# First version of the whole GNN layer: layer norm and projection, edge grouping by destination window, in-chunk merging of equal sources by matmul, and accumulating scatter into four tables, with hand-written semaphores

A Trainium2 kernel in raw Bass, reviewed for correctness before it was run.

## The reference

~~~python
import numpy as np
import jax
import jax.numpy as jnp
def _softmax(x, axis=-1):
    return jax.nn.softmax(x, axis=axis)
def _gelu(x):
    return jax.nn.gelu(x, approximate=True)
def _silu(x):
    return jax.nn.silu(x)
def _sigmoid(x):
    return jax.nn.sigmoid(x)
def _layernorm(x, axis=-1, eps=1e-05):
    m = jnp.mean(x, axis=axis, keepdims=True)
    v = jnp.var(x, axis=axis, keepdims=True)
    return (x - m) / jnp.sqrt(v + eps)
def _scatter_add(tgt, idx, src, axis=0):
    return tgt.at[idx].add(src)
def _segment_sum(src, seg, n):
    return jax.ops.segment_sum(src, seg, n)
kernel_name = 'mk_gnn_preln_d1_gnn_r8_34202f'
def setup_inputs(seed: int=0):
    np.random.seed(seed)
    _w = jnp.asarray
    def _rec_inputs():
        import jax
        import jax.numpy as jnp
        _gk = jax.random.key(seed)
        x = -0.000202 + 1 * jax.random.normal(jax.random.fold_in(_gk, 1), (6250, 128), jnp.float32)
        _s = jax.random.randint(jax.random.fold_in(_gk, 2), (100000,), 0, 6250, jnp.int32)
        _d = jax.random.randint(jax.random.fold_in(_gk, 3), (100000,), 0, 6250, jnp.int32)
        _loop = jnp.arange(6250, dtype=jnp.int32)
        src = jnp.concatenate([_s, _d, _loop])
        dst = jnp.concatenate([_d, _s, _loop])
        _o = jnp.argsort(dst, stable=True)
        src = src[_o]
        dst = dst[_o]
        edge_attr_32 = 0.000103221 + 1.00003 * jax.random.normal(jax.random.fold_in(_gk, 12), (206250, 32), jnp.float32)
        edge_weight = jax.random.uniform(jax.random.fold_in(_gk, 13), (206250,), jnp.float32, 0.0, 1)
        return (x, src, dst, edge_attr_32, edge_weight)
    x, src, dst, edge_attr_32, edge_weight = _rec_inputs()
    def _L0_gnn_setup():
        import jax, jax.numpy as jnp
        import numpy as np
        N_NODES = 6250
        N_EDGES = 200000
        IN_CH = 128
        EDGE_DIM = 32
        OUT_CH = 128
        key = jax.random.key(seed)
        ks = jax.random.split(key, 6)
        x = jax.random.normal(ks[0], (N_NODES, IN_CH), dtype=jnp.float32)
        row = jax.random.randint(ks[1], (N_EDGES,), 0, N_NODES, dtype=jnp.int32)
        col = jax.random.randint(ks[2], (N_EDGES,), 0, N_NODES, dtype=jnp.int32)
        norm = jax.random.uniform(ks[3], (N_EDGES,), dtype=jnp.float32)
        edge_attr = jax.random.normal(ks[4], (N_EDGES, EDGE_DIM), dtype=jnp.float32)
        fan = IN_CH + EDGE_DIM + OUT_CH
        std = jnp.sqrt(6.0 / fan)
        W = jax.random.uniform(ks[5], (IN_CH + EDGE_DIM, OUT_CH), dtype=jnp.float32, minval=-std, maxval=std)
        b = jnp.zeros((OUT_CH,), dtype=jnp.float32)
        return {'x': x, 'row': row, 'col': col, 'norm': norm, 'edge_attr': edge_attr, 'W': W, 'b': b}
    _L0_gnn_all = _L0_gnn_setup()
    _L0_gnn_in = {k: v for k, v in _L0_gnn_all.items() if k in ('W', 'b')}
    del _L0_gnn_all
    return {'x': x, 'src': src, 'dst': dst, 'edge_attr_32': edge_attr_32, 'edge_weight': edge_weight, 'L0_gnn_W': _L0_gnn_in['W'], 'L0_gnn_b': _L0_gnn_in['b']}
def reference(x, src, dst, edge_attr_32, edge_weight, L0_gnn_W, L0_gnn_b):
    import jax
    import jax.numpy as jnp
    def _L0_gnn_ref(x, row, col, norm, edge_attr, W, b):
        import jax, jax.numpy as jnp
        import numpy as np
        N_NODES = 6250
        N_EDGES = 200000
        IN_CH = 128
        EDGE_DIM = 32
        OUT_CH = 128
        msg_x = norm[:, None] * x[col]
        agg = jax.ops.segment_sum(msg_x, row, num_segments=N_NODES)
        msg_e = norm[:, None] * edge_attr
        agg_e = jax.ops.segment_sum(msg_e, row, num_segments=N_NODES)
        out = jnp.concatenate([agg, agg_e], axis=1)
        return out @ W + b
    h = jnp.maximum(_layernorm(x, axis=-1), 0.0)
    x = x + _L0_gnn_ref(h, src, dst, edge_weight, edge_attr_32, L0_gnn_W, L0_gnn_b)
    return x
_drawn_inputs = setup_inputs
def setup_inputs(seed=0):
    import zlib
    import numpy as np
    out = dict(_drawn_inputs(seed))
    spreads = {'L0_gnn_b': (0.0, 0.541)}
    factors = {}
    for name, (base, spread) in spreads.items():
        noise = np.random.default_rng([zlib.crc32(name.encode()), seed]).standard_normal(out[name].shape)
        drawn = base * np.exp(spread * noise) if base else spread * noise
        out[name] = jnp.asarray(drawn.astype(out[name].dtype))
    for name, factor in factors.items():
        out[name] = (out[name] * factor).astype(out[name].dtype)
    return out
~~~

## The kernel

A first version; none has passed the check yet.

The kernel normalises and projects the node features once. It then walks the edges, sorted by `dst`, in groups of 1536, each group needing only a 95-row window of projected rows. For each 128-edge chunk, matmuls expand the messages and sum those that share a source, and a power-of-two column marks the first edge of each source so that only its row is scattered. Indirect accumulating DMAs add the rows into four DRAM tables, which are summed at the end. The five engines form a software pipeline over chunk triples, ordered by explicit semaphores.

~~~python
from contextlib import ExitStack
import concourse.bass as bass
from concourse import mybir
ALU = mybir.AluOpType
ACT = mybir.ActivationFunctionType
AX = mybir.AxisListType
F32 = mybir.dt.float32
BF16 = mybir.dt.bfloat16
I32 = mybir.dt.int32
P = 128
TRIPLE = 3
CHUNKS = 12
TRIPLES = CHUNKS // TRIPLE
GROUP = CHUNKS * P
SLOTS = 3
TURN = SLOTS * TRIPLES
TABLES = 4
ROWS_RING = 6
LAG = 2
START = 8
NEVER = 8192
def gnn_kernel(nc, x, src, dst, edge_attr, edge_weight, W, b, out):
    N, F = x.shape
    E, D = edge_attr.shape
    WIN = P - D - 1
    ONE = WIN
    NG = -(-E // (GROUP * SLOTS)) * SLOTS
    TURNS = NG // SLOTS
    PAD = NG * GROUP - E
    TAIL = E - GROUP
    FULL = (NG - 1) * GROUP
    NT = -(-N // P)
    NF = N // P
    NR = N - NF * P
    QUAD = 4
    QUADS = -(-NT // QUAD)
    WINDOWS = -(-N // WIN)
    G_ROWS = (NT + 1) * P
    G_ALL = -(-(N + WINDOWS * WIN) // P) * P
    C1 = F + 1
    assert F == P and D == 32 and 0 <= PAD < GROUP and CHUNKS * SLOTS % TABLES == 0 and TURN % ROWS_RING == 0
    tables = [nc.dram_tensor(f"table{r}", (N, F), F32).ap() for r in range(TABLES)]
    g_dram = nc.dram_tensor("g_rows", (G_ALL, F), F32).ap()
    w_dram = nc.dram_tensor("weights_padded", (NG * GROUP,), F32).ap()
    hl_dram = nc.dram_tensor("src_high_low", (2, NG * GROUP), BF16).ap()
    ends_dram = nc.dram_tensor("group_ends", (2, 2 * NG), I32).ap()
    ctx = ExitStack()
    with ctx:
        def sb(name, shape, dt):
            return ctx.enter_context(nc.sbuf_tensor(name, shape, dt))
        def bank(name):
            return ctx.enter_context(nc.psum_tensor(name, [P, 512], F32))
        def sem(name):
            return ctx.enter_context(nc.semaphore(name))
        ident = sb("ident", [P, P], F32)
        ones2 = sb("ones2", [2, P], BF16)
        slot_no = sb("slot_no", [P, WIN], I32)
        slot_nof = sb("slot_nof", [P, WIN], F32)
        power_i = sb("power_i", [P, 1], I32)
        power = power_i[:].bitcast(F32)
        limit = sb("limit", [P, 1], F32)
        part_no = sb("part_no", [P, 1], I32)
        one_row = sb("one_row", [P, 1], F32)
        ramp_i = sb("ramp_i", [1, WINDOWS], I32)
        live = sb("live", [P, 1], F32)
        x_sb = sb("x_sb", [P, NT, F], F32)
        xb_sb = sb("xb_sb", [P, NT, F], F32)
        b_sb = sb("b_sb", [P, F], F32)
        wx_sb = sb("wx_sb", [F, F], F32)
        stats = sb("stats", [P, NT, 6], F32)
        mv = sb("mv", [P, NT, 2], F32)
        var_eps = sb("var_eps", [P, NT], F32)
        sigma = sb("sigma", [P, NT], F32)
        rstd = sb("rstd", [P, NT], F32)
        h_sb = sb("h_sb", [P, NT, F], F32)
        hT_sb = sb("hT_sb", [P, 2, QUAD, P], F32)
        g_sb = sb("g_sb", [P, NT + 1, F], F32)
        zeros = sb("zeros", [P, N // 2], F32)
        src_all = sb("src_all", [P, NG * CHUNKS], I32)
        high_i = sb("high_i", [P, NG * CHUNKS], I32)
        high = sb("high", [P, NG * CHUNKS], BF16)
        low = sb("low", [P, NG * CHUNKS], BF16)
        HALF = GROUP // 2
        DP = 2 * NG // 3
        dst_all = sb("dst_all", [DP, 3, HALF], I32)
        ends = sb("ends", [DP, 2, 3], I32)
        ends_row = sb("ends_row", [1, 2, NG, 2], I32)
        ends_bc = sb("ends_bc", [P, NG, 2], I32)
        row_min = sb("row_min", [1, NG], I32)
        row_max = sb("row_max", [1, NG], I32)
        row_span = sb("row_span", [1, NG], I32)
        widest = sb("widest", [1, 1], F32)
        more = sb("more", [1, WINDOWS], F32)
        more_n = sb("more_n", [1, 1], F32)
        passes_i = sb("passes_i", [1, 1], I32)
        win_base = sb("win_base", [P, NG], F32)
        ea_sb = sb("ea_sb", [P, SLOTS, CHUNKS, D], F32)
        src_sb = sb("src_sb", [P, SLOTS, CHUNKS], I32)
        dst_sb = sb("dst_sb", [P, SLOTS, CHUNKS], I32)
        w_sb = sb("w_sb", [P, SLOTS, CHUNKS], F32)
        hl_sb = sb("hl_sb", [2, SLOTS, GROUP], BF16)
        G_sb = sb("G_sb", [P, SLOTS, C1], F32)
        q_sb = sb("q_sb", [P, SLOTS, CHUNKS], F32)
        X_sb = sb("X_sb", [P, SLOTS, CHUNKS, P], F32)
        S_sb = sb("S_sb", [P, 2, TRIPLE, P], F32)
        M_sb = sb("M_sb", [P, 2, TRIPLE, P], F32)
        rows_sb = sb("rows_sb", [P, ROWS_RING, TRIPLE, C1], F32)
        later = sb("later", [P, ROWS_RING, TRIPLE], F32)
        index = sb("index", [P, ROWS_RING, TRIPLE], I32)
        bc_ps = [bank(f"bc_ps{i}") for i in range(2)]
        M_ps = [bank(f"M_ps{i}") for i in range(2)]
        Y_ps = [bank(f"Y_ps{i}") for i in range(2)]
        x_in = [sem(f"x_in{i}") for i in range(4)]
        w_in = sem("w_in")
        dst_in = sem("dst_in")
        src_in = sem("src_in")
        zeros_set = sem("zeros_set")
        const_set = sem("const_set")
        g_slots_set = sem("g_slots_set")
        x_tail_set = sem("x_tail_set")
        ends_set = sem("ends_set")
        ends_out = sem("ends_out")
        ends_in = sem("ends_in")
        chain = sem("chain")
        passes_set = sem("passes_set")
        hl_set = sem("hl_set")
        hl_out = sem("hl_out")
        w_out = sem("w_out")
        x_bias_set = sem("x_bias_set")
        table_set = [sem(f"table_set{r}") for r in range(TABLES)]
        stat_set = sem("stat_set")
        h_set = sem("h_set")
        sigma_set = sem("sigma_set")
        hT_ready = sem("hT_ready")
        hT_set = sem("hT_set")
        g_ready = sem("g_ready")
        g_set = sem("g_set")
        g_out = sem("g_out")
        group_in = [sem(f"group_in{s}") for s in range(SLOTS)]
        q_set = sem("q_set")
        same_row = sem("same_row")
        same_set = sem("same_set")
        M_ready = sem("M_ready")
        M_set = sem("M_set")
        Y_ready = sem("Y_ready")
        rows_set = sem("rows_set")
        later_set = sem("later_set")
        index_set = sem("index_set")
        sent = sem("sent")
        table_done = [sem(f"table_done{r}") for r in range(TABLES)]
        live_cleared = sem("live_cleared")
        windows_moved = sem("windows_moved")
        added = sem("added")
        sum_in = [sem(f"sum_in{i}") for i in range(2)]
        sum_set = sem("sum_set")
        sum_chain = sem("sum_chain")
        sum_out = [sem(f"sum_out{i}") for i in range(2)]
        def done(t):
            return t + 1 + START
        def all_turns(eng, turn):
            eng.wait_ge(passes_set, 1)
            passes = eng.value_load(passes_i[0:1, 0:1], min_val=1, max_val=WINDOWS)
            turn(0, 0, 0, True)
            with eng.Fori(1, TURNS) as i:
                turn(0, i, i, False)
            with eng.If(passes > 1):
                with eng.Fori(1, passes) as p:
                    with eng.Fori(0, TURNS) as i:
                        turn(p, p * TURNS + i, i, False)
            return passes
        block = ctx.enter_context(nc.Block())
        cuts = [0, 12, 24, 36, NF]
        STEP = 7
        steps = [(t, min(t + STEP, NF)) for t in range(0, NF, STEP)]
        def rows_of(a, t0, t1):
            return a[t0 * P:t1 * P, :].rearrange("(t p) f -> p t f", p=P)
        acc_in = [[x_sb[:, 0:STEP], x_sb[:, STEP:2 * STEP], x_sb[:, 2 * STEP:3 * STEP], x_sb[:, 3 * STEP:4 * STEP]],
                  [h_sb[:, 0:STEP], h_sb[:, STEP:2 * STEP], h_sb[:, 2 * STEP:3 * STEP], h_sb[:, 3 * STEP:4 * STEP]]]
        parts = [(t0, t1, P) for t0, t1 in steps] + [(NF, NF + 1, NR)]
        def final_loads(sp):
            for i, (t0, t1, np_) in enumerate(parts):
                if i >= 2:
                    sp.wait_ge(sum_out[i % 2], 16 * (i // 2))
                for r in range(TABLES):
                    to = acc_in[i % 2][r][0:np_, 0:t1 - t0, :]
                    of = rows_of(tables[r], t0, t1) if np_ == P else tables[r][NF * P:N, :]
                    sp.dma_start(to if np_ == P else to[:, 0, :], of).then_inc(sum_in[i % 2], 16)
        @block.sync
        def _(sp):
            x_tiles = x[0:NF * P, :].rearrange("(t p) f -> p t f", p=P)
            for i in range(4):
                sp.dma_start(x_sb[:, cuts[i]:cuts[i + 1], :], x_tiles[:, cuts[i]:cuts[i + 1], :]).then_inc(x_in[i], 16)
            sp.wait_ge(x_tail_set, 1)
            sp.dma_start(x_sb[0:NR, NF, :], x[NF * P:N, :]).then_inc(x_in[3], 16)
            sp.dma_start(wx_sb[:], W[0:F, :]).then_inc(w_in, 16)
            sp.wait_ge(ends_set, 1)
            for a in range(2):
                sp.dma_start(ends_dram[a, :].rearrange("(p s) -> p s", s=3), ends[:, a, :]).then_inc(ends_out, 16)
            sp.wait_ge(ends_out, 32)
            sp.dma_start(ends_row[:].rearrange("o a g h -> o (a g h)"), ends_dram.rearrange("a g -> (a g)")[None, :]).then_inc(ends_in, 16)
            sp.dma_start(ends_bc[:].rearrange("p g h -> p (g h)"), ends_dram[0, :].partition_broadcast(P)).then_inc(ends_in, 16)
            sp.wait_ge(hl_set, 2)
            for r, part in enumerate((high, low)):
                sp.dma_start(hl_dram[r, :].rearrange("(p c) -> p c", p=P), part[:]).then_inc(hl_out, 16)
            sp.wait_ge(g_slots_set, 1)
            for s in range(SLOTS):
                sp.dma_start(G_sb[WIN + 1:P, s, 0:F], W[F:F + D, :]).then_inc(w_in, 16)
            for i in range(4):
                t0, t1 = cuts[i], cuts[i + 1] if i < 3 else NT + 1
                sp.wait_ge(g_set, min(t1 // QUAD, QUADS))
                sp.dma_start(g_dram[t0 * P:t1 * P, :].rearrange("(t p) f -> p t f", p=P), g_sb[:, t0:t1, :]).then_inc(g_out, 16)
            sp.wait_ge(w_out, 48)
            sp.wait_ge(hl_out, 32)
            sp.wait_ge(g_out, 64)
            def turn(p, n, i, first):
                for s in range(SLOTS):
                    group = i * SLOTS + s
                    whole = n * SLOTS + s
                    if s == SLOTS - 1 and not first:
                        over = (i // (TURNS - 1)) * PAD
                        e0 = nc.s_assert_within(group * GROUP - over, 0, TAIL)
                    else:
                        e0 = group * GROUP
                    sp.wait_ge(index_set, done(whole * TRIPLES - SLOTS * TRIPLES + TRIPLES - 1))
                    sp.dma_start(hl_sb[:, s, :], hl_dram[:, bass.ds(group * GROUP, GROUP)]).then_inc(group_in[s], 16)
                    for to, of in ((src_sb, src), (dst_sb, dst), (w_sb, w_dram)):
                        at = e0 if of is not w_dram else group * GROUP
                        sp.dma_start(to[:, s, :], of[bass.ds(at, GROUP)].rearrange("(p k) -> p k", p=P)).then_inc(group_in[s], 16)
                    sp.dma_start(ea_sb[:, s, :, :], edge_attr[bass.ds(e0, GROUP), :].rearrange("(p k) d -> p k d", p=P)).then_inc(group_in[s], 16)
                    base = sp.value_load(row_min[0:1, bass.ds(group, 1)], min_val=0, max_val=N - 1)
                    sp.dma_start(G_sb[0:WIN, s, 0:F], g_dram[bass.ds(base + p * WIN, WIN), :]).then_inc(group_in[s], 16)
            all_turns(sp, turn)
            sp.wait_ge(added, 1)
            final_loads(sp)
        @block.scalar
        def _(act):
            flat = dst_all[:].rearrange("p s c -> p (s c)")
            row = 3 * HALF
            most = 80
            act.dma_start(flat[0:most, :], dst[0:most * row].rearrange("(p c) -> p c", c=row)).then_inc(dst_in, 16)
            act.dma_start(flat[most:DP - 1, :], dst[most * row:(DP - 1) * row].rearrange("(p c) -> p c", c=row)).then_inc(dst_in, 16)
            act.dma_start(flat[DP - 1:DP, 0:HALF], dst[None, (DP - 1) * row:FULL]).then_inc(dst_in, 16)
            act.dma_start(flat[DP - 1:DP, HALF:row], dst[None, TAIL:E]).then_inc(dst_in, 16)
            row = NG * CHUNKS
            most = 112
            act.dma_start(src_all[0:most, :], src[0:most * row].rearrange("(p c) -> p c", c=row)).then_inc(src_in, 16)
            act.dma_start(src_all[most:P - 1, :], src[most * row:(P - 1) * row].rearrange("(p c) -> p c", c=row)).then_inc(src_in, 16)
            act.dma_start(src_all[P - 1:P, 0:row - GROUP], src[None, (P - 1) * row:FULL]).then_inc(src_in, 16)
            act.dma_start(src_all[P - 1:P, row - GROUP:row], src[None, TAIL:E]).then_inc(src_in, 16)
            act.dma_start(b_sb[:], b.partition_broadcast(P)).then_inc(w_in, 16)
            act.dma_start(w_dram[0:FULL].rearrange("(p c) -> p c", p=P), edge_weight[0:FULL].rearrange("(p c) -> p c", p=P)).then_inc(w_out, 16)
            act.dma_start(w_dram[None, FULL + PAD:NG * GROUP], edge_weight[None, FULL:E]).then_inc(w_out, 16)
            act.wait_ge(zeros_set, 1)
            act.dma_start(w_dram[None, FULL:FULL + PAD], zeros[0:1, 0:PAD]).then_inc(w_out, 16)
            for r in range(1, TABLES):
                for half in range(2):
                    act.dma_start(tables[r].rearrange("n f -> (n f)").rearrange("(p h c) -> h p c", p=P, h=2)[half], zeros[:]).then_inc(table_set[r], 16)
            act.wait_ge(src_in, 64)
            act.wait_ge(hl_set, 1)
            act.copy(high[:], high_i[:]).then_inc(hl_set, 1)
            for q in range(QUADS):
                n = min(QUAD, NT - q * QUAD)
                act.wait_ge(h_set, q + 1)
                act.sqrt(sigma[:, q * QUAD:q * QUAD + n], var_eps[:, q * QUAD:q * QUAD + n]).then_inc(sigma_set, 1)
                act.wait_ge(hT_ready, q + 1)
                if q >= 2:
                    act.wait_ge(g_ready, q - 1)
                act.copy(hT_sb[:, q % 2, 0:n, :], bc_ps[q % 2][:, 0:n * P].rearrange("p (t c) -> p t c", c=P)).then_inc(hT_set, 1)
            act.wait_ge(x_bias_set, 1)
            act.dma_start(rows_of(tables[0], 0, NF), xb_sb[:, 0:NF, :]).then_inc(table_set[0], 16)
            act.dma_start(tables[0][NF * P:N, :], xb_sb[0:NR, NF, :]).then_inc(table_set[0], 16)
            act.sem_inc(M_set, START)
            act.sem_inc(rows_set, START)
            def copy_M(t, u):
                act.wait_ge(M_ready, done(t))
                act.wait_ge(Y_ready, done(t - 2))
                act.copy(M_sb[:, u % 2].rearrange("p k c -> p (k c)"), M_ps[u % 2][:, 0:TRIPLE * P]).then_inc(M_set, 1)
            def copy_rows(t, u):
                act.wait_ge(Y_ready, done(t))
                act.wait_ge(sent, done(t - ROWS_RING + 2))
                act.copy(rows_sb[:, u % ROWS_RING].rearrange("p k c -> p (k c)"), Y_ps[u % 2][:, 0:TRIPLE * C1]).then_inc(rows_set, 1)
            def turn(p, n, i, first):
                for u in range(TURN):
                    t = n * TURN + u
                    copy_M(t, u)
                    if not (first and u == 0):
                        copy_rows(t - 1, (u - 1) % TURN)
            passes = all_turns(act, turn)
            copy_rows(passes * (TURNS * TURN) - 1, TURN - 1)
            for i, (t0, t1, np_) in enumerate(parts):
                act.wait_ge(sum_set, i + 1)
                of = acc_in[i % 2][0][0:np_, 0:t1 - t0, :]
                to = rows_of(out, t0, t1) if np_ == P else out[NF * P:N, :]
                act.dma_start(to, of if np_ == P else of[:, 0, :]).then_inc(sum_out[i % 2], 16)
            for i in range(2):
                act.wait_ge(sum_out[i], 16 * ((len(parts) + 1 - i) // 2))
        @block.gpsimd
        def _(pool):
            pool.memset(x_sb[:, NF, :], 0.0).then_inc(x_tail_set, 1)
            pool.memset(ident[:], 0.0).then_inc(const_set, 1)
            pool.wait_ge(const_set, 1)
            pool.affine_select(out=ident[:], in_=ident[:], compare_op=ALU.not_equal, fill=1.0, base=0, pattern=[[-1, P]], channel_multiplier=1).then_inc(const_set, 1)
            pool.memset(ones2[:], 1.0).then_inc(const_set, 1)
            pool.iota(slot_no[:], [[1, WIN]], base=0, channel_multiplier=0).then_inc(const_set, 1)
            pool.iota(power_i[:], [[1, 1]], base=(127 + 63) << 23, channel_multiplier=-(1 << 23)).then_inc(const_set, 1)
            pool.iota(part_no[:], [[1, 1]], base=0, channel_multiplier=1).then_inc(const_set, 1)
            pool.iota(ramp_i[:], [[WIN, WINDOWS]], base=WIN, channel_multiplier=0).then_inc(const_set, 1)
            pool.memset(live[:], 1.0).then_inc(const_set, 1)
            pool.memset(G_sb[:], 0.0).then_inc(g_slots_set, 1)
            pool.memset(g_sb[:, NT, :], 0.0).then_inc(g_slots_set, 1)
            pool.wait_ge(w_in, 80)
            for i in range(4):
                pool.wait_ge(x_in[i], 16 + 16 * (i == 3))
                t0, t1 = cuts[i], cuts[i + 1] + (i == 3)
                last = pool.tensor_tensor(xb_sb[:, t0:t1, :], x_sb[:, t0:t1, :], b_sb[:].unsqueeze(1).to_broadcast([P, t1 - t0, F]), ALU.add)
            last.then_inc(x_bias_set, 1)
            pool.sem_inc(sent, START)
            for r in range(TABLES):
                pool.wait_ge(table_set[r], 32)
            bound = pool.alloc_register("last_row")
            def turn(p, n, i, first):
                for u in range(TURN):
                    t = n * TURN + u
                    for k in range(TRIPLE):
                        c = u * TRIPLE + k
                        r = c % TABLES
                        before = n * (TURN * TRIPLE // TABLES) + c // TABLES
                        pool.wait_ge(table_done[r], before * 16)
                        if k == 0:
                            pool.wait_ge(index_set, done(t))
                        pool.reg_alu(bound, pool.zero_reg, N - 1, ALU.add)
                        pool.indirect_dma_start(
                            tables[r], bass.IndirectOffsetOnAxis(index[:, u % ROWS_RING, k:k + 1], 0),
                            rows_sb[:, u % ROWS_RING, k, 0:F], None, bounds_check=bound, oob_is_err=False,
                            compute_op=ALU.add, engine_sem=sent if k == TRIPLE - 1 else None).then_inc(table_done[r], 16)
            passes = all_turns(pool, turn)
            for r in range(TABLES):
                pool.wait_ge(table_done[r], passes * (TURNS * TURN * TRIPLE // TABLES * 16))
            pool.sem_inc(added, 1)
        @block.vector
        def _(dve):
            steps_done = [0]
            def small(ins):
                steps_done[0] += 1
                ins.then_inc(chain, 1)
                dve.wait_ge(chain, steps_done[0])
            dve.memset(zeros[:], 0.0).then_inc(zeros_set, 1)
            dve.wait_ge(dst_in, 64)
            dve.tensor_reduce(ends[:, 0, :], dst_all[:], AX.X, ALU.min)
            dve.tensor_reduce(ends[:, 1, :], dst_all[:], AX.X, ALU.max).then_inc(ends_set, 1)
            dve.wait_ge(src_in, 64)
            dve.tensor_scalar(high_i[:], src_all[:], -P, None, ALU.bitwise_and).then_inc(hl_set, 1)
            dve.wait_ge(hl_set, 1)
            dve.tensor_tensor(low[:], src_all[:], high_i[:], ALU.subtract).then_inc(hl_set, 1)
            dve.wait_ge(const_set, 8)
            dve.tensor_copy(slot_nof[:], slot_no[:])
            dve.tensor_scalar(limit[:], power, 2.5, None, ALU.mult)
            small(dve.tensor_scalar(one_row[:], part_no[:], float(ONE), None, ALU.is_equal))
            dve.wait_ge(g_slots_set, 2)
            for s in range(SLOTS):
                for k in range(CHUNKS):
                    dve.tensor_copy(X_sb[:, s, k, ONE:ONE + 1], power)
                last = dve.tensor_copy(G_sb[:, s, F:C1], one_row[:])
            small(last)
            def scale_g(q):
                n = min(QUAD, NT - q * QUAD)
                t0 = q * QUAD
                dve.wait_ge(sigma_set, q + 1)
                small(dve.reciprocal(rstd[:, t0:t0 + n], sigma[:, t0:t0 + n]))
                dve.wait_ge(g_ready, q + 1)
                dve.tensor_tensor(g_sb[:, t0:t0 + n, :], M_ps[q % 2][:, 0:n * P].rearrange("p (t c) -> p t c", c=P),
                                  rstd[:, t0:t0 + n].unsqueeze(2).to_broadcast([P, n, F]), ALU.mult).then_inc(g_set, 1)
            for q in range(QUADS):
                t0, t1 = q * QUAD, min(q * QUAD + QUAD, NT)
                i = [j for j in range(4) if cuts[j] <= t0 < cuts[j + 1] + (j == 3)][0]
                dve.wait_ge(x_in[i], 16 + 16 * (i == 3))
                for t in range(t0, t1):
                    last = dve.bn_stats(stats[:, t, :], x_sb[:, t, :])
                small(last)
                for t in range(t0, t1):
                    last = dve.bn_aggr(mv[:, t, :], stats[:, t, :])
                small(last)
                dve.tensor_scalar(var_eps[:, t0:t1], mv[:, t0:t1, 1], 1e-5, None, ALU.add)
                for t in range(t0, t1):
                    last = dve.tensor_scalar(h_sb[:, t, :], x_sb[:, t, :], mv[:, t, 0:1], 0.0, ALU.subtract, ALU.max)
                last.then_inc(h_set, 1)
                if q >= 2:
                    scale_g(q - 2)
            for q in range(QUADS - 2, QUADS):
                scale_g(q)
            dve.wait_ge(ends_in, 32)
            dve.tensor_tensor(row_min[:], ends_row[:, 0, :, 0], ends_row[:, 0, :, 1], ALU.min)
            small(dve.tensor_tensor(row_max[:], ends_row[:, 1, :, 0], ends_row[:, 1, :, 1], ALU.max))
            dve.tensor_tensor(win_base[:], ends_bc[:, :, 0], ends_bc[:, :, 1], ALU.min)
            small(dve.tensor_tensor(row_span[:], row_max[:], row_min[:], ALU.subtract))
            small(dve.tensor_reduce(widest[:], row_span[:], AX.X, ALU.max))
            small(dve.tensor_scalar(more[:], ramp_i[:], widest[:, 0:1], None, ALU.is_le))
            small(dve.tensor_reduce(more_n[:], more[:], AX.X, ALU.add))
            dve.tensor_scalar(passes_i[:], more_n[:], 1.0, None, ALU.add).then_inc(passes_set, 1)
            dve.sem_inc(same_set, START)
            dve.sem_inc(index_set, START)
            dve.sem_inc(later_set, START)
            def prepare(p, i, n, s):
                group = i * SLOTS + s
                whole = n * SLOTS + s
                if s == 0:
                    dve.wait_ge(windows_moved, p)
                dve.wait_ge(group_in[s], (n + 1) * (6 * 16))
                dve.tensor_scalar(q_sb[:, s, :], dst_sb[:, s, :], win_base[:, bass.ds(group, 1)], None, ALU.subtract).then_inc(q_set, 1)
                dve.scalar_tensor_tensor(X_sb[:, s, :, WIN + 1:P], ea_sb[:, s, :, :], live[:, 0:1],
                                         w_sb[:, s, :].unsqueeze(2).to_broadcast([P, CHUNKS, D]), ALU.mult, ALU.mult)
                dve.wait_ge(q_set, whole + 1)
            def make_X_S(t, u):
                s, v = u // TRIPLES, u % TRIPLES
                for k in range(TRIPLE * v, TRIPLE * v + TRIPLE):
                    dve.tensor_scalar(X_sb[:, s, k, 0:WIN], slot_nof[:], q_sb[:, s, k:k + 1], w_sb[:, s, k:k + 1], ALU.is_equal, ALU.mult)
                dve.wait_ge(same_row, done(t))
                dve.wait_ge(M_ready, done(t - 2))
                dve.tensor_tensor(S_sb[:, u % 2], bc_ps[u % 2][:, 0:TRIPLE * P].rearrange("p (k c) -> p k c", c=P),
                                  src_sb[:, s, TRIPLE * v:TRIPLE * v + TRIPLE].unsqueeze(2).to_broadcast([P, TRIPLE, P]),
                                  ALU.is_equal).then_inc(same_set, 1)
            def make_index(t, u):
                s, v = u // TRIPLES, u % TRIPLES
                o = u % ROWS_RING
                dve.wait_ge(rows_set, done(t))
                dve.tensor_scalar(later[:, o, :], rows_sb[:, o, :, F], limit[:, 0:1], float(NEVER), ALU.is_gt, ALU.mult).then_inc(later_set, 1)
                dve.wait_ge(later_set, done(t))
                dve.tensor_tensor(index[:, o, :], later[:, o, :], src_sb[:, s, TRIPLE * v:TRIPLE * v + TRIPLE], ALU.add).then_inc(index_set, 1)
            def turn(p, n, i, first):
                for u in range(TURN):
                    t = n * TURN + u
                    if u % TRIPLES == 0:
                        prepare(p, i, n, u // TRIPLES)
                    make_X_S(t, u)
                    if not (first and u < LAG):
                        make_index(t - LAG, (u - LAG) % TURN)
            dve.wait_ge(passes_set, 1)
            passes = dve.value_load(passes_i[0:1, 0:1], min_val=1, max_val=WINDOWS)
            turn(0, 0, 0, True)
            with dve.Fori(1, TURNS) as i:
                turn(0, i, i, False)
            with dve.If(passes > 1):
                with dve.Fori(1, passes) as p:
                    dve.memset(live[:], 0.0).then_inc(live_cleared, 1)
                    dve.wait_ge(live_cleared, p)
                    dve.tensor_scalar(win_base[:], win_base[:], float(WIN), None, ALU.add).then_inc(windows_moved, 1)
                    with dve.Fori(0, TURNS) as i:
                        turn(p, p * TURNS + i, i, False)
            for u in range(TURN - LAG, TURN):
                make_index(passes * (TURNS * TURN) - TURN + u, u)
            for i, (t0, t1, np_) in enumerate(parts):
                n = t1 - t0
                dve.wait_ge(sum_in[i % 2], 16 * TABLES * (i // 2 + 1))
                acc = [a[0:np_, 0:n, :] for a in acc_in[i % 2]]
                for r in range(1, TABLES - 1):
                    dve.tensor_tensor(acc[0], acc[0], acc[r], ALU.add).then_inc(sum_chain, 1)
                    dve.wait_ge(sum_chain, i * (TABLES - 2) + r)
                dve.tensor_tensor(acc[0], acc[0], acc[TABLES - 1], ALU.add).then_inc(sum_set, 1)
        @block.tensor
        def _(pe):
            pe.wait_ge(const_set, 8)
            pe.wait_ge(w_in, 80)
            def project(q):
                n = min(QUAD, NT - q * QUAD)
                pe.wait_ge(hT_set, q + 1)
                if q >= 2:
                    pe.wait_ge(g_set, q - 1)
                for t in range(n):
                    last = pe.matmul(M_ps[q % 2][:, t * P:(t + 1) * P], hT_sb[:, q % 2, t, :], wx_sb[:], start=True, stop=True)
                last.then_inc(g_ready, 1)
            for q in range(QUADS):
                n = min(QUAD, NT - q * QUAD)
                pe.wait_ge(h_set, q + 1)
                if q >= 2:
                    pe.wait_ge(hT_set, q - 1)
                for t in range(n):
                    last = pe.transpose(bc_ps[q % 2][:, t * P:(t + 1) * P], h_sb[:, q * QUAD + t, :], ident[:])
                last.then_inc(hT_ready, 1)
                if q >= 1:
                    project(q - 1)
            project(QUADS - 1)
            pe.sem_inc(same_row, START)
            pe.sem_inc(M_ready, START)
            pe.sem_inc(Y_ready, START)
            pe.wait_ge(g_set, QUADS)
            def spread(t, u, n):
                s, v = u // TRIPLES, u % TRIPLES
                if v == 0:
                    pe.wait_ge(group_in[s], (n + 1) * (6 * 16))
                pe.wait_ge(same_set, done(t - 2))
                hl = hl_sb[:, s, :].rearrange("r (p k) -> r k p", k=CHUNKS)[:, TRIPLE * v:TRIPLE * v + TRIPLE, :]
                pe.matmul(bc_ps[u % 2][:, 0:TRIPLE * P].rearrange("p (k c) -> p k c", c=P), ones2[:], hl, start=True, stop=True).then_inc(same_row, 1)
            def sum_same(t, u):
                s, v = u // TRIPLES, u % TRIPLES
                pe.wait_ge(same_set, done(t))
                pe.wait_ge(M_set, done(t - 2))
                for k in range(TRIPLE):
                    last = pe.matmul(M_ps[u % 2][:, k * P:(k + 1) * P], X_sb[:, s, TRIPLE * v + k, :], S_sb[:, u % 2, k, :], start=True, stop=True)
                last.then_inc(M_ready, 1)
            def messages(t, u):
                s = u // TRIPLES
                pe.wait_ge(M_set, done(t))
                pe.wait_ge(rows_set, done(t - 2))
                for k in range(TRIPLE):
                    last = pe.matmul(Y_ps[u % 2][:, k * C1:(k + 1) * C1], M_sb[:, u % 2, k, :], G_sb[:, s, :], start=True, stop=True)
                last.then_inc(Y_ready, 1)
            def turn(p, n, i, first):
                for u in range(TURN):
                    t = n * TURN + u
                    spread(t, u, n)
                    if not (first and u < 1):
                        sum_same(t - 1, (u - 1) % TURN)
                    if not (first and u < 2):
                        messages(t - 2, (u - 2) % TURN)
            passes = all_turns(pe, turn)
            end = passes * (TURNS * TURN)
            sum_same(end - 1, TURN - 1)
            messages(end - 2, TURN - 2)
            messages(end - 1, TURN - 1)
_INS = ["x", "src", "dst", "edge_attr_32", "edge_weight", "L0_gnn_W", "L0_gnn_b"]
_OUTS = [((6250, 128), "float32")]
def kernel(**inputs):
    import numpy as _np
    import concourse.bacc as _bacc
    from concourse import mybir as _mybir
    from concourse.bass_utils import run_bass_kernel_spmd as _run
    nc = _bacc.Bacc("TRN2", target_bir_lowering=False, num_devices=1)
    arrays, args = {}, []
    for name in _INS:
        a = _np.ascontiguousarray(inputs[name])
        arrays[f"in_{name}_dram"] = a
        args.append(nc.dram_tensor(f"in_{name}_dram", a.shape, _mybir.dt.from_np(a.dtype), kind="ExternalInput").ap())
    for i, (shape, dtype) in enumerate(_OUTS):
        dt = _mybir.dt.from_np(_np.dtype(dtype))
        args.append(nc.dram_tensor(f"out_{i}_dram", shape, dt, kind="ExternalOutput").ap())
    gnn_kernel(nc, *args)
    r = _run(nc, [arrays], core_ids=[0])
    return r.results[0]["out_0_dram"]
~~~

## The check

The check is the build for the chip, then a run in the instruction-level simulator with its race detector on. The run must end, and the outputs must be finite and agree with the reference within bounds. The ways it can end:

A. it passes
B. a data race: two accesses to the same memory (SBUF, PSUM or DRAM) that nothing orders, a PSUM bank conflict among them
C. a semaphore race: a wait that different increments can meet, or an increment or clear that is not ordered with a wait and can change what the wait sees
D. deadlock or hang: instructions wait on each other for ever, whether the build finds the cycle, the simulator stops, or the run times out
E. NaN or inf turns up in an output or on the way
F. wrong values: finite, but they differ from the reference by more than the check allows
G. a read of memory that was never written or still holds another tile's data, or an access out of bounds
H. the build refuses the kernel: no space, an operand or instruction that the hardware rules do not allow, or a check of the builder such as low-precision accumulation
I. the chip stops the program with an error

## The review, before the run

**Constants.** NG=135, TURNS=45, PAD=1110, TAIL=204714, NT=49, QUADS=13. A group spans about 47 destinations, below 95, so `passes` is 1 and the extra-pass branch does not run.

**Space.** SBUF sums to about 206.8 KB per partition, under the roughly 208 KiB that the Trainium skill's SBUF page leaves usable. Six PSUM banks are used.

**Main pipeline.**
- `bc_ps`, `M_ps` and `Y_ps` alternate on `u % 2`. Each PE write waits for the reader two triples back (`same_set`, `M_set`, `rows_set`).
- `S_sb` and `M_sb` are guarded by `M_ready` and `Y_ready` at `done(t - 2)`.
- A slot's reload waits for `index_set` of the last triple three groups earlier. That covers every reader of `G_sb`, `X_sb`, `hl_sb` and `src_sb`.
- `group_in` gets six DMAs per load, and every wait is for all 96.
- `rows_sb` triple t overwrites t-6 after `sent` t-4. By then the `table_done` waits have covered all three DMAs of t-6.
- Following PE, ACT, DVE and Pool through one trip shows no cycle. START=8 covers the negative lags.

**Scatter.** Each table has one accumulating DMA in flight. Duplicate sources in a chunk get index 8192 or more and fall outside the bound.

**Numerics.** The high and low parts of `src` are exact in bf16. The first edge of a source sums to below 2 powers and a later one to at least 3, so the 2.5 limit separates them. Zero weights hide the overlap in the last group. `rstd` may follow the ReLU and projection because it is a positive row scale.

**Ending.** `added` follows all `table_done` waits. Loads and stores alternate on `sum_in` and `sum_out` with full counts.

**Doubtful place 1, `hl_set`.** It receives three increments:
- DVE on `high_i`
- ACT on `act.copy(high[:], high_i[:]).then_inc(hl_set, 1)`
- DVE on `dve.tensor_tensor(low[:], ...).then_inc(hl_set, 1)`

The last two run on different engines after the same wait for 1, and nothing orders them against each other. SP then has `sp.wait_ge(hl_set, 2)` and sends both `high` and `low` to `hl_dram`. Either increment can bring the count to 2, so the wait proves only one of the two tensors complete. Each is 1620 elements per partition, so the finishing times are close. The count needed is 3, or one semaphore per producer. This is an ambiguous wait first, with an unordered read of `low` or `high` behind it.

**Doubtful place 2, the last `g_dram` store.** For i=3, t1 is NT+1=50. `min(t1 // QUAD, QUADS)` is then min(12, 13)=12. Tile 48 belongs to quad 12, whose `scale_g(12)` gives the 13th increment. The DMA reads `g_sb[:, 36:50, :]` after 12, so nothing orders its read of tile 48 against the DVE write. It may even read unwritten bytes. This is a data race, but it comes much later in SP's program than the `hl_set` wait.

**Other waits.** `w_in` 80, `x_in[3]` 32, `w_out` 48, `dst_in` and `src_in` 64, `ends_out` and `ends_in` 32 are all totals. `g_slots_set` and `const_set` are raised by Pool alone, and `chain` by DVE alone. The zero tile at `NT` is ordered through DVE's wait on `g_slots_set` 2.

**Build risk.** The negative immediate of `bitwise_and` and the register-offset scalar `win_base[:, bass.ds(group, 1)]` are unusual but look legal.

The least trust belongs to `sp.wait_ge(hl_set, 2)`. Its semaphore is the only one with unordered producers and a wait below the total. It is reached before the `g_set` fault. The remaining uncertainty is whether the detector reports the ambiguous wait itself or the unordered access behind it.

A 2%, B 37%, C 50%, D 2%, E 1%, F 1%, G 2%, H 4%, I 1%.

Forecast: C

## The result

The version failed with a semaphore race.

~~~text
SemaphoreRace: SP (I-66) waits for semaphore $116 hl_set >= 2, which can be met by DVE (I-1489) (incremented it to 1), DVE (I-1491) (incremented it to 2) and also by DVE (I-1489) (incremented it to 1), Activation (I-502) (incremented it to 3): on hardware the wait may pass after either.
~~~

## The repair

A later version passed the same check. Against the failing version:

~~~diff
--- before.py
+++ after.py
@@ -123,7 +123,9 @@
         ends_in = sem("ends_in")
         chain = sem("chain")
         passes_set = sem("passes_set")
-        hl_set = sem("hl_set")
+        high_i_set = sem("high_i_set")
+        high_set = sem("high_set")
+        low_set = sem("low_set")
         hl_out = sem("hl_out")
         w_out = sem("w_out")
         x_bias_set = sem("x_bias_set")
@@ -137,6 +139,7 @@
         g_set = sem("g_set")
         g_out = sem("g_out")
         group_in = [sem(f"group_in{s}") for s in range(SLOTS)]
+        slot_taken = sem("slot_taken")
         q_set = sem("q_set")
         same_row = sem("same_row")
         same_set = sem("same_set")
@@ -199,7 +202,8 @@
             sp.wait_ge(ends_out, 32)
             sp.dma_start(ends_row[:].rearrange("o a g h -> o (a g h)"), ends_dram.rearrange("a g -> (a g)")[None, :]).then_inc(ends_in, 16)
             sp.dma_start(ends_bc[:].rearrange("p g h -> p (g h)"), ends_dram[0, :].partition_broadcast(P)).then_inc(ends_in, 16)
-            sp.wait_ge(hl_set, 2)
+            sp.wait_ge(high_set, 1)
+            sp.wait_ge(low_set, 1)
             for r, part in enumerate((high, low)):
                 sp.dma_start(hl_dram[r, :].rearrange("(p c) -> p c", p=P), part[:]).then_inc(hl_out, 16)
             sp.wait_ge(g_slots_set, 1)
@@ -207,7 +211,7 @@
                 sp.dma_start(G_sb[WIN + 1:P, s, 0:F], W[F:F + D, :]).then_inc(w_in, 16)
             for i in range(4):
                 t0, t1 = cuts[i], cuts[i + 1] if i < 3 else NT + 1
-                sp.wait_ge(g_set, min(t1 // QUAD, QUADS))
+                sp.wait_ge(g_set, min(-(-t1 // QUAD), QUADS))
                 sp.dma_start(g_dram[t0 * P:t1 * P, :].rearrange("(t p) f -> p t f", p=P), g_sb[:, t0:t1, :]).then_inc(g_out, 16)
             sp.wait_ge(w_out, 48)
             sp.wait_ge(hl_out, 32)
@@ -222,6 +226,7 @@
                     else:
                         e0 = group * GROUP
                     sp.wait_ge(index_set, done(whole * TRIPLES - SLOTS * TRIPLES + TRIPLES - 1))
+                    sp.sem_inc(slot_taken, 1)
                     sp.dma_start(hl_sb[:, s, :], hl_dram[:, bass.ds(group * GROUP, GROUP)]).then_inc(group_in[s], 16)
                     for to, of in ((src_sb, src), (dst_sb, dst), (w_sb, w_dram)):
                         at = e0 if of is not w_dram else group * GROUP
@@ -256,8 +261,8 @@
                 for half in range(2):
                     act.dma_start(tables[r].rearrange("n f -> (n f)").rearrange("(p h c) -> h p c", p=P, h=2)[half], zeros[:]).then_inc(table_set[r], 16)
             act.wait_ge(src_in, 64)
-            act.wait_ge(hl_set, 1)
-            act.copy(high[:], high_i[:]).then_inc(hl_set, 1)
+            act.wait_ge(high_i_set, 1)
+            act.copy(high[:], high_i[:]).then_inc(high_set, 1)
             for q in range(QUADS):
                 n = min(QUAD, NT - q * QUAD)
                 act.wait_ge(h_set, q + 1)
@@ -349,9 +354,9 @@
             dve.tensor_reduce(ends[:, 0, :], dst_all[:], AX.X, ALU.min)
             dve.tensor_reduce(ends[:, 1, :], dst_all[:], AX.X, ALU.max).then_inc(ends_set, 1)
             dve.wait_ge(src_in, 64)
-            dve.tensor_scalar(high_i[:], src_all[:], -P, None, ALU.bitwise_and).then_inc(hl_set, 1)
-            dve.wait_ge(hl_set, 1)
-            dve.tensor_tensor(low[:], src_all[:], high_i[:], ALU.subtract).then_inc(hl_set, 1)
+            dve.tensor_scalar(high_i[:], src_all[:], -P, None, ALU.bitwise_and).then_inc(high_i_set, 1)
+            dve.wait_ge(high_i_set, 1)
+            dve.tensor_tensor(low[:], src_all[:], high_i[:], ALU.subtract).then_inc(low_set, 1)
             dve.wait_ge(const_set, 8)
             dve.tensor_copy(slot_nof[:], slot_no[:])
             dve.tensor_scalar(limit[:], power, 2.5, None, ALU.mult)
~~~

## Which parts matter

Each of these was run through the same check:

- only the part of the repair at lines 140 to 140 (from `q_set = sem("q_set")`) of the failing version: failed with a semaphore race, as before
- only the part of the repair at lines 210 to 210 (from `sp.wait_ge(g_set, min(t1 // QUAD, QUADS))`) of the failing version: failed with a semaphore race, as before
- the repair without its part at lines 210 to 210 (from `sp.wait_ge(g_set, min(t1 // QUAD, QUADS))`) of the failing version: failed with a data race ("RaceCondition: Single-core race (core 0) / WRITE(g_sb) without proper synchronization with prior op READ(g_sb) that updates g_out to 64, but this WRITE only waited on g_out >= 0. The prior op is SDMA packets on HWDGE queue of SP (qSPDynamicHW) engines 0,1,2,3,4,5,6,7,8,9,10,11,12,13,14,15 (#18 on engine 0). / Prior Instruction I-80 :  SP DMACopy wait:S[g_set]>=12 out=[dt.float32@g_rows_set+589824:[[128, 128], [16384, 14], [1, 128]]] in=[dt.float32@g_sb_set+4608:[[6400, 128], [128, 14], [1, 128]]] queue=qSPDynamicHW mode=Copy oob_is_err=True cce_op=AluOpT")
- the repair without its part at lines 225 to 225 (from `sp.dma_start(hl_sb[:, s, :], hl_dram[:, bass.ds(group * GROUP, GROUP)]`) of the failing version: passed the check

## Why

`hl_set` counts three events. DVE raises it after writing `high_i`. It is then raised by ACT's `act.copy(high[:], high_i[:]).then_inc(hl_set, 1)` and by DVE's `dve.tensor_tensor(low[:], src_all[:], high_i[:], ALU.subtract).then_inc(hl_set, 1)`. ACT and DVE both wait only for the count 1, so nothing orders the copy into `high` against the subtraction into `low`.

SP passes at `sp.wait_ge(hl_set, 2)` and then sends both `high` and `low` to `hl_dram`. The count 2 means `high_i` plus one of the two tensors, and it does not say which.

The tool's message follows this arithmetic. In the simulated order, DVE (I-1489) made it 1, DVE (I-1491) made it 2, and Activation (I-502) made it 3. I-1489 with I-502 would also meet the wait. In the first case `high` may be unfinished when SP starts its DMAs, and in the second `low` may be.

The repair gives each tensor its own semaphore: `high_i_set`, `high_set` and `low_set`. Each is incremented once, by one instruction. SP now has `sp.wait_ge(high_set, 1)` and `sp.wait_ge(low_set, 1)`, so both producers must be complete before either DMA starts. This is a cure: the missing ordering is supplied, and the check is not merely silenced. Keeping `hl_set` and waiting for 3, the total, should order the same events (not run).

A second fault stood behind the first. The last `g_dram` store covers tiles 36 to 49, so its `t1` is 50, and `min(t1 // QUAD, QUADS)` asks for 12 increments of `g_set`. Tile 48 belongs to quad 12, whose `scale_g` gives the 13th increment. The repair rounds up with `-(-t1 // QUAD)`, which gives 13. The earlier cuts, 12, 24 and 36, divide by 4 and are unaffected.

The runs of parts separate the two:
- The rounding alone still failed with the semaphore race, so it does nothing for the reported fault.
- The repair without the rounding failed with a data race on `g_sb`, at the DMA that waited `S[g_set]>=12`. The new `hl` semaphores are in that run, and the semaphore race was gone. The passing version therefore needs the rounding too.

`slot_taken` has nothing to do with either fault. Nothing shown waits on it. Its declaration alone left the semaphore race, and the repair without `sp.sem_inc(slot_taken, 1)` passed.

The three new semaphores were not run with nothing else changed. The run without the rounding still held the `slot_taken` lines, but since nothing waits on that semaphore they add no ordering. The runs do not show whether the failing version would have produced wrong numbers, because the check stopped at the wait. The printed data race message is cut before it names the writing instruction. That it is `scale_g` on quad 12 comes from the code.

## On a chip

It could do harm on a chip: the Trainium skill's "Trainium Architecture — The Big Picture" says the engines run in parallel and synchronise only through semaphores, so the wait may pass after either producer and a DMA may copy `high` or `low` before it is finished. By the code, a wrong `hl_dram` would spoil the source comparison in `S_sb` and lose or misplace edge sums with no error. No chip run is shown, and the timing may often hide it.

## The review in hindsight

The forecast was right and named the exact wait. The deciding step was to list the producers of `hl_set`, count three increments, see that "The last two run on different engines after the same wait for 1", and compare that with SP's wait for 2. The review also gave a sound reason for choosing C over B: the ambiguous wait comes before the unordered read behind it.

Its second doubtful place was right as well. It worked out 12 against the 13th increment for tile 48, called it a data race, and put it later in SP's program. The run of the repair without the rounding reported that very DMA, waiting on `S[g_set]>=12`.

The pipeline guards it passed as safe were not contradicted. In particular, the slot reload through `index_set` needed no more ordering, since the repair passed without the `slot_taken` increment. No real flaw stands out.

## What to carry to other kernels

For every semaphore, list each increment with its engine, and accept a wait below the total only if the set of increments that meets it is the same in every order the kernel allows. Where two engines produce parts that a third needs together, give each producer its own semaphore and wait on both, or wait on a shared one for the total. Where a wait count comes from dividing an end index by a batch size, round up, cap the count at the number of increments that will come, and try the last, partial batch with real numbers. After one race is removed, check again, because a second may stand behind it, as `g_set` did here.
